# A change to a kernel

A Trainium2 kernel in raw Bass. Each change is traced through the code before it is run; then its result is given, and at the end why.

## The inputs

From the reference program:

~~~python
kernel_name = 'mk_seq_preln_d2_jaxref_r8_7bec94'
~~~

The reference program's inputs, by name, type and shape:

~~~text
L0_attn_hidden_states: float32 [2, 512, 256]
L0_attn_k_cache: float32 [2, 512, 16, 16]
L0_attn_v_cache: float32 [2, 512, 16, 16]
L0_attn_cos: float32 [2, 512, 16]
L0_attn_sin: float32 [2, 512, 16]
L0_attn_Wq: float32 [256, 256]
L0_attn_Wk: float32 [256, 256]
L0_attn_Wv: float32 [256, 256]
L0_attn_Wo: float32 [256, 256]
L0_attn_Wg: float32 [256, 256]
L0_attn_Wb: float32 [256, 16]
L0_attn_conv_wq: float32 [256, 4]
L0_attn_conv_wk: float32 [256, 4]
L0_attn_conv_wv: float32 [256, 4]
L0_attn_norm_w: float32 [16]
L0_ffn_gate_w: float32 [8, 256]
L0_ffn_expert_fc1: float32 [8, 176, 256]
L0_ffn_expert_fc2: float32 [8, 176, 256]
L0_ffn_expert_proj: float32 [8, 256, 176]
L0_ffn_shared_fc1: float32 [704, 256]
L0_ffn_shared_fc2: float32 [704, 256]
L0_ffn_shared_proj: float32 [256, 704]
L0_ffn_shared_gate_w: float32 [1, 256]
L1_attn_Wqkv: float32 [256, 2560]
L1_attn_Wo: float32 [2048, 256]
L1_ffn_gate_w: float32 [16, 256]
L1_ffn_w_gate: float32 [16, 176, 256]
L1_ffn_w_up: float32 [16, 176, 256]
L1_ffn_w_down: float32 [16, 256, 176]
~~~

## The kernel

This version passes the check below. Parts that the changes do not touch are left out, as marked.

~~~python
from contextlib import ExitStack
import numpy as np
import concourse.bass as bass
from concourse import mybir
P = 128
BATCH, SEQ, DIM = 2, 512, 256
TOK = BATCH * SEQ
NT = TOK // P
KD = DIM // P
HALF = TOK // 2
EPS = 1e-5
H0, D0, CONV = 16, 16, 4
# ... lines 13 to 15 left out
HQ, HKV, DH = 16, 2, 128
# ... lines 17 to 23 left out
MOE = [(8, 2, 176, 704), (16, 6, 176, 0)]
MOE_TILES = [-(-(e * f + s) // P) for e, k, f, s in MOE]
# ... lines 26 to 29 left out
NB = (TOK * MOE[0][1] + MOE[0][0] * (P - 1)) // P
WE = 2 * KD * MOE[0][2] + 2 * DIM
HR = P // 2
NP1 = -(-((HALF * MOE[1][1] + MOE[1][0] * (HR - 1)) // HR) // 2)
XW = DIM + MOE[1][0]
# ... lines 35 to 43 left out
        self.sem, self.n = sem, 0
# ... lines 45 to 47 left out
def build(nc, io):
    ctx = ExitStack()
    with ctx:
        def sb(name, shape, dt=F32):
            return ctx.enter_context(nc.sbuf_tensor(name, shape, dt))
        def sem(name):
            return ctx.enter_context(nc.semaphore(name))
        bank = [ctx.enter_context(nc.psum_tensor(f"bank{i}", [P, 512], F32)) for i in range(8)]
# ... lines 56 to 81 left out
        s_xres = Signal(sem("s_xres"))
# ... lines 83 to 86 left out
        ln_std, ln_xn, ln_tp, ln_xT = (sem(f"ln_{n}") for n in ("std", "xn", "tp", "xT"))
        class Norm:
            def dve(self, dve, arrived):
                for half in range(2):
# ... lines 91 to 102 left out
                    for n in range(half * 4, half * 4 + 4):
                        nc.vector.tensor_scalar(xn[:, n, :], x_sb[:, n, :], mv[:, n, 0:1], rstd[:, n:n + 1],
                                                ALU.subtract, ALU.mult).then_inc(ln_xn, 1)
# ... lines 106 to 109 left out
            def act_turn(self, act, half):
                for k in range(KD):
                    q = half * KD + k
                    act.wait_ge(ln_tp, q + 1)
                    nc.scalar.copy(xnT[:, k, half * HALF:(half + 1) * HALF], bank[q][:]).then_inc(ln_xT, 1)
            def pe_turn(self, pe, half):
                pe.wait_ge(ln_xn, 4 * (half + 1))
# ... lines 117 to 123 left out
        rest = make_rest(nc, io, sem, sb, arena, bank, dict(
# ... lines 125 to 127 left out
        attn0 = make_attn0(nc, io, sem, sb, arena, bank, rest, dict(
# ... lines 129 to 133 left out
        def _(sp):
            for j in range(2):
                sp.dma_start(x_sb[:, 2 * j:2 * j + 2, :], io["x"][:, 2 * j:2 * j + 2, :]).then_inc(s_x[j].sem, 16)
            sp.dma_start(ident[:], io["ident"]).then_inc(s_id.sem, 16)
            for j in range(2, 4):
                sp.dma_start(x_sb[:, 2 * j:2 * j + 2, :], io["x"][:, 2 * j:2 * j + 2, :]).then_inc(s_x[j].sem, 16)
            sp.dma_start(w0[:, 0:2], io["w0"][:, 0:2]).then_inc(s_wk.sem, 16)
            sp.dma_start(headmask[:], io["headmask"]).then_inc(s_cst.sem, 16)
            sp.dma_start(conv_w[:], io["conv_w"]).then_inc(s_cst.sem, 16)
            sp.wait_ge(s_id.sem, 16)
            sp.dma_start(w0[:, 2:5], io["w0"][:, 2:5]).then_inc(s_wr.sem, 16)
            for dst, name in consts:
                sp.dma_start(dst[:], io[name]).then_inc(s_const.sem, 16)
# ... lines 147 to 174 left out
def make_rest(nc, io, sem, sb, arena, bank, g):
# ... lines 176 to 178 left out
    s_xres, s_const, n_const = g["s_xres"], g["s_const"], g["n_const"]
    ln_st, ln_mv, ln_rs, ln_std, ln_xn, ln_tp, ln_xT = (
# ... lines 181 to 187 left out
    NGRP, NH = BATCH * HKV, BATCH * HQ
# ... lines 189 to 200 left out
    FE, HB = MOE[0][2], MOE[0][2] // 2
# ... lines 202 to 216 left out
    E1, K1, GU1 = MOE[1][0], MOE[1][1], 2 * KD * FE
    w1_dn = at(0, E1 * 2 * DIM)
    w1_gu = at(23296, E1 * GU1)
    xa = [at(o, 4 * XW).rearrange("p (t d) -> p t d", t=4) for o in (36812, 14600)]
# ... lines 221 to 225 left out
    NY = 18
    py = [at(8192 + DIM * i, DIM) for i in range(16)] + [at(20000 + DIM * i, DIM) for i in range(2)]
    wbg = at(20640, 2 * GU1).rearrange("p (r n) -> p r n", r=2)
    wbd = at(36812, 2 * 2 * DIM).rearrange("p (r n) -> p r n", r=2)
# ... lines 230 to 235 left out
    sidx1 = sb("sidx1", [P, 2, K1, 4], mybir.dt.int32)
    ridx = sb("ridx", [P, 2, NP1], mybir.dt.int32)
    tab1 = sb("tab1", [P, 2, 2, 2 * NP1], mybir.dt.int32)
    wk1 = sb("wk1", [P, 2, K1, 4])
    rows1 = [nc.dram_tensor(f"rows1_{h}", (NP1 * P, XW), F32, kind="Internal").ap() for h in range(2)]
# ... lines 241 to 260 left out
    class Scratch:
        def __init__(self, s, base):
            E, NE = MOE[s][0], MOE_GATES[s]
# ... lines 264 to 305 left out
    def cuts_of(s, i):
        E, _, F, _ = MOE[s]
# ... lines 308 to 328 left out
    for n in range(NH):
        if n in K_AT:
            order.append(f"k{K_AT[n]}")
        if n < NH - 1:
# ... lines 333 to 335 left out
    rot = {name: r for r, name in enumerate(order)}
# ... lines 337 to 343 left out
    s_wq = [sem(f"a1_wq{j}") for j in range(2)]
# ... lines 345 to 348 left out
    s_pl, s_pf, s_tab, s_zf, s_rows, s_we = (sem(f"ds_{n}") for n in ("pl", "pf", "tab", "zf", "rows", "we"))
    MK, PS, SX = (1, 4), (2, 5), (3, 6)
    ZF, SC = 16 * 5, 16 * 16
    n_we = 16 * (sum(len(cuts_of(0, i)) for i in range(SHARED)) + MOE[0][0])
    s_sy, s_cx = sem("ds_sy"), Signal(sem("ds_cx"))
    s_ga = [sem(f"ds_ga{e}") for e in range(3)]
# ... lines 355 to 361 stand in the diff
    s_ys, ys_0 = s_cb + s_st, NBL + NBL
    s_px, s_pxe, s_pgu, s_psi, s_pm, s_pt, s_pte, s_pyd, s_pye = (
        s_bx, s_bxe, s_bg, s_bsi, s_bm, s_bt, s_bte, s_bd, s_bye)
    n_we1 = n_we + 16 * (sum(len(cuts_of(1, i)) for i in range(MOE_TILES[1])) + E1)
    ZF1, SC1, R0 = ZF + 16 * 16, 16 * 4 * K1, 10
    p_x, p_gu, p_h, p_y = bank[2][:, 0:DIM], (bank[3], bank[4]), bank[5][:, 0:2 * P], bank[0][:, 0:DIM]
    p_pos = (bank[2], bank[1])
    class Rest:
        def ln_stats(self, dve, e):
            sl = 2 * (e % 4)
            dve.wait_ge(s_xres.sem, LN_RES[e])
            for i, n in enumerate(LN[e]):
                ln_st.by(nc.vector.bn_stats(stats[:, sl + i, :], x_sb[:, n, :]))
            dve.wait_ge(ln_st.sem, ln_st.n)
            for i in range(2):
                ln_mv.by(nc.vector.bn_aggr(mv[:, sl + i, :], stats[:, sl + i, :]))
        def ln_std(self, act, e):
            sl = 2 * (e % 4)
            act.wait_ge(ln_mv.sem, NT + 2 * e + 2)
            nc.scalar.activation(std[:, sl:sl + 2], mv[:, sl:sl + 2, 1], ACT.Sqrt, bias=eps_ln[:]).then_inc(ln_std, 1)
        def ln_norm(self, dve, e):
# ... lines 383 to 388 left out
            for i, n in enumerate(LN[e]):
                nc.vector.tensor_scalar(self.normed(e, n), x_sb[:, n, :], mv[:, sl + i, 0:1], rstd[:, sl + i:sl + i + 1],
                                        ALU.subtract, ALU.mult).then_inc(ln_xn, 1)
        def normed(self, e, n):
            return xn[:, n, :] if e < 8 else xa[n // 4][:, n % 4, 0:DIM]
        def ln_turn(self, pe, e):
            pe.wait_ge(ln_xn, NT + 2 * e + 2)
            for k in range(KD):
                for i, n in enumerate(LN[e]):
                    mm = nc.tensor.transpose(LN_BANK[e][:, (2 * k + i) * P:(2 * k + i + 1) * P],
                                             self.normed(e, n)[:, k * P:(k + 1) * P], ident[:])
            mm.then_inc(ln_tp, 1)
        def ln_evac(self, act, e):
# ... lines 402 to 409 left out
            nc.scalar.copy(dst, src).then_inc(ln_xT, 1)
        def logits(self, pe, r):
            s, need, bk = RT[r]
            NE = MOE_GATES[s]
            pe.wait_ge(ln_xT, 4 + need)
            for l in range(4):
                for k in range(KD):
                    c = r % 2 * HALF + l * P
                    mm = nc.tensor.matmul(bk[:, l * NE:(l + 1) * NE], xnT[:, k, c:c + P], rw[s][:, k, :],
                                          start=(k == 0), stop=(k == KD - 1), skip_group_check=True)
            mm.then_inc(s_lg, 1)
# ... lines 421 to 423 left out
        def route_a(self, dve, r):
            s, _, bk = RT[r]
            E, NE, c = MOE[s][0], MOE_GATES[s], scr[r]
            ps = bk[:, 0:4 * NE].rearrange("p (t e) -> p t e", e=NE)[:, :, 0:E]
            dve.wait_ge(s_lg, r + 1)
            self.step(dve, nc.vector.tensor_reduce(c.sm[:, 0, :], ps, AX.X, ALU.max))
            nc.vector.tensor_tensor(c.lg[:], ps, c.sm[:, 0, :].unsqueeze(2).to_broadcast([P, 4, E]),
                                    ALU.subtract).then_inc(s_sub, 1)
# ... lines 432 to 456 left out
        def route_b3(self, dve, r):
            s = RT[r][0]
            E, K, c, step = MOE[s][0], MOE[s][1], scr[r], self.step
            step(dve, nc.vector.tensor_reduce(c.lg[:], c.gt[:], AX.X, ALU.add))
            if s == 0:
                step(dve, nc.vector.tensor_scalar(dp.mk[:, r, :, :], c.lg[:], float(K), None, ALU.is_lt))
                nc.vector.tensor_reduce(dp.mks[:, r, :], dp.mk[:, r, :, :].rearrange("p t e -> p e t"), AX.X,
                                        ALU.add).then_inc(s_pl, 1)
                step(dve, nc.vector.tensor_scalar(c.sm[:, 2, :], c.sm[:, 2, :], 1.0, None, ALU.add))
                step(dve, nc.vector.reciprocal(c.cw[:, :, E], c.sm[:, 2, :]))
                return
            step(dve, nc.vector.tensor_scalar(c.mk, c.lg[:], float(K), None, ALU.is_lt))
            nc.vector.tensor_reduce(c.mks, c.mk.rearrange("p t e -> p e t"), AX.X, ALU.add).then_inc(s_pl, 1)
        def places1(self, pe, h):
            c, bk = scr[2 + h], p_pos[h]
            pe.wait_ge(s_pl, MK1[h])
            if h:
                pe.wait_ge(s_oT, 2 * NH)
            mm = nc.tensor.matmul(bk[:, 0:4 * E1], causal_t[:], c.mk.rearrange("p t e -> p (t e)"),
                                  start=True, stop=False, skip_group_check=True)
            for l in range(3):
                mm = nc.tensor.matmul(bk[:, E1 * (l + 1):4 * E1].rearrange("p (t e) -> p t e", e=E1), ones[:],
                                      c.mk[:, l:l + 1, :].to_broadcast([P, 3 - l, E1]),
                                      start=False, stop=(l == 2), skip_group_check=True)
            mm = nc.tensor.matmul(bk[:, 4 * E1:5 * E1], ones[:], c.mks, start=True, stop=True, skip_group_check=True)
            mm.then_inc(s_pf, 1)
        def pick(self, dve, c, src):
            for k in range(K1):
                ins = nc.vector.scalar_tensor_tensor(out=c.tk[:, k, :, :], in0=c.lg[:], scalar=float(k), in1=src,
# ... lines 486 to 488 left out
        def rows1_read(self, dve, h):
            dve.wait_ge(s_pf, 2 + h + 1)
            nc.vector.tensor_copy(scr[2 + h].pos_cnt, p_pos[h][:, 0:5 * E1]).then_inc(s_pl, 1)
        def rows1_index(self, dve, h):
            c, step = scr[2 + h], self.step
            bc = lambda a, n: a.unsqueeze(1).to_broadcast([P, E1, n])
            dve.wait_ge(s_pl, RD1[h])
            step(dve, nc.vector.tensor_tensor(c.over, c.cnt.unsqueeze(2).to_broadcast([P, E1, 8]), bc(c_edge1[:], 8), ALU.is_gt))
            step(dve, nc.vector.tensor_reduce(c.nb, c.over, AX.X, ALU.add))
            step(dve, nc.vector.tensor_tensor(c.prod, tri[1][:].rearrange("p (i j) -> p i j", i=E1), bc(c.nb, E1), ALU.mult))
            step(dve, nc.vector.tensor_reduce(c.cb, c.prod, AX.X, ALU.add))
            step(dve, nc.vector.tensor_scalar(c.dl, c.cb, float(HR), -1.0, ALU.mult, ALU.add))
            step(dve, nc.vector.tensor_tensor(c.pos, c.pos,
                                              c.dl.unsqueeze(1).to_broadcast([P, 4, E1]), ALU.add))
            nc.vector.scalar_tensor_tensor(out=xa[h][:, :, DIM:XW], in0=c.lg[:], scalar=float(HALF),
                                           in1=tokid[:].unsqueeze(2).to_broadcast([P, 4, E1]),
                                           op0=ALU.mult, op1=ALU.add).then_inc(s_pl, 1)
            self.pick(dve, c, c.pos)
            step(dve, nc.vector.tensor_reduce(c.sf, c.tk, AX.X, ALU.add))
            nc.vector.tensor_copy(sidx1[:, h], c.sf).then_inc(s_pl, 1)
# ... lines 509 to 513 left out
        def rows1_edges(self, dve, h):
            c, step = scr[2 + h], self.step
            for o in (0, NP1):
                s_r.by(nc.vector.tensor_tensor(c.ge[:, o:o + NP1, :], c_row1[:, o:o + NP1].unsqueeze(2).to_broadcast([P, NP1, E1]),
                                               c.dl.unsqueeze(1).to_broadcast([P, NP1, E1]), ALU.is_ge))
            dve.wait_ge(s_r.sem, s_r.n)
# ... lines 520 to 527 stand in the diff
                dve.wait_ge(s_zf, ZF1)
            for u in range(2):
                q = slice(u * HR, (u + 1) * HR)
                s_r.by(nc.vector.tensor_tensor(oh[h][q], ej[q, u, :].unsqueeze(2).to_broadcast([HR, NP1, E1]),
                                               c_exp1[q].unsqueeze(1).to_broadcast([HR, NP1, E1]), ALU.is_equal))
        def rows1_back(self, dve, h):
            c, step = scr[2 + h], self.step
            dve.wait_ge(s_r.sem, s_r.n)
            dve.wait_ge(s_ext, 16 * (h + 1))
            step(dve, nc.vector.tensor_tensor(oh[h], oh[h], ext[h], ALU.mult))
            step(dve, nc.vector.tensor_reduce(c.ej[:, 0:NP1], oh[h], AX.X, ALU.add))
            step(dve, nc.vector.scalar_tensor_tensor(out=c.ej[:, NP1:2 * NP1], in0=c.ej[:, 0:NP1], scalar=0.0, in1=c_none1[:],
                                                     op0=ALU.is_equal, op1=ALU.mult))
            nc.vector.tensor_tensor(ridx[:, h, :], c.ej[:, 0:NP1], c.ej[:, NP1:2 * NP1], ALU.add).then_inc(s_rx1, 1)
# ... lines 542 to 548 left out
        def pair_gate_up(self, pe, J, off):
            pe.wait_ge(s_pxe, NB + J + 1)
            if J < 2:
                pe.wait_ge(s_th, 3 * NH - 2 + J)
            else:
                pe.wait_ge(s_pm, NB + J - 1)
            if J == 0:
                pe.wait_ge(s_we, n_we1)
            pe.wait_ge(s_wbg, J + 1)
            wide = lambda w: w.rearrange("p (y k n) -> p k y n", y=2, k=KD)
            w = wide(w1_gu[:, bass.ds(off[0], GU1)]), wide(wbg[:, J % 2, :])
            for k in range(KD):
                for u in range(2):
                    mm = nc.tensor.matmul(p_gu[J % 2][u * HR:(u + 1) * HR, 0:2 * FE].rearrange("p (y n) -> p y n", y=2),
# ... lines 563 to 565 left out
        def pair_hidden(self, pe, J):
            pe.wait_ge(s_pm, NB + J + 1)
            if J:
                pe.wait_ge(s_pte, NB + J)
            else:
                pe.wait_ge(s_th, 3 * NH)
            for q in range(2):
                mm = nc.tensor.transpose(p_h[0:HB, q * P:(q + 1) * P], ph[:, J % 2, q * HB:(q + 1) * HB], ident[:])
            mm.then_inc(s_pt, 1)
        def pair_down(self, pe, J, off):
            pe.wait_ge(s_pte, NB + J + 1)
            if J == 0:
# ... lines 578 to 584 stand in the diff
                for u in range(2):
                    mm = nc.tensor.matmul(p_y[u * HR:(u + 1) * HR, :], phT[0:HB, J % 2, q, u * HR:(u + 1) * HR],
                                          w[u][:, q, :], start=(q == 0), stop=(q == 1), skip_group_check=True)
            mm.then_inc(s_pyd, 1)
# ... lines 589 to 596 stand in the diff
                act.wait_ge(s_pgu, NB + J - 1)
            elif J == 0:
# ... lines 599 to 612 stand in the diff
                eng.wait_ge(s_pgu, NB + J - 1)
            src = p_x.rearrange("p (k n) -> p k n", k=KD)
            if J < 2:
                nc.vector.tensor_copy(pxT[:, J % 2, :, :], src).then_inc(s_pxe, 1)
            else:
                nc.scalar.copy(pxT[:, J % 2, :, :], src).then_inc(s_pxe, 1)
        def pair_silu(self, act, J):
            act.wait_ge(s_pgu, NB + J + 1)
# ... lines 621 to 631 stand in the diff
            if J >= 2:
                dve.wait_ge(s_pt, NB + J - 1)
            nc.vector.tensor_tensor(ph[:, J % 2, :], ps_[:, J % 2, :], p_gu[J % 2][:, FE:2 * FE], ALU.mult).then_inc(s_pm, 1)
        def pair_h(self, dve, J):
            dve.wait_ge(s_pt, NB + J + 1)
# ... lines 637 to 653 stand in the diff
                pool.wait_ge(s_rx1, h + 1)
            if J and J % 4 == 0:
                pool.wait_ge(s_ret, RE0 + 16 * J)
            pool.wait_ge(s_pye, NB + J + 1)
            nc.gpsimd.indirect_dma_start(ret[h], bass.IndirectOffsetOnAxis(ap=ridx[:, h, j:j + 1], axis=0),
                                         py[J % NY], None).then_inc(s_ret, 16)
        def add_back(self, dve, h, i):
# ... lines 661 to 667 left out
            (s_cx if k < K1 - 1 else s_xres).by(ins)
        def places(self, pe, r):
            bk, E, o = bank[7], MOE[0][0], 32 * r
            pe.wait_ge(s_one, 4)
            pe.wait_ge(s_pl, MK[r])
            if r == 0:
                pe.wait_ge(s_xres.sem, 4)
# ... lines 675 to 689 left out
        def place_read(self, dve, r):
            dve.wait_ge(s_pf, r + 1)
            ps = bank[7][:, 32 * r:32 * r + 32].rearrange("p (t e) -> p t e", e=8)
            nc.vector.tensor_tensor(dp.pos[:, r, :, :], ps, c_base[:].unsqueeze(1).to_broadcast([P, 4, 8]),
                                    ALU.add).then_inc(s_pl, 1)
        def place_rows(self, dve, r):
            c, step = scr[r], self.step
            dve.wait_ge(s_pl, PS[r])
            for k in range(2):
                ins = nc.vector.scalar_tensor_tensor(out=dp.tk[:, k, :, :], in0=c.lg[:], scalar=float(k), in1=dp.pos[:, r, :, :],
# ... lines 700 to 703 left out
            nc.vector.tensor_copy(sidx[:, r, :, :], dp.sf).then_inc(s_pl, 1)
            for k in range(2):
                ins = nc.vector.scalar_tensor_tensor(out=dp.tk[:, k, :, :], in0=c.lg[:], scalar=float(k), in1=c.ex[:],
# ... lines 707 to 710 left out
        def block_table(self, dve):
# ... lines 712 to 727 left out
            nc.vector.tensor_scalar(tab[:, 0, :], dp.row, float(E * CAP // P), float(P), ALU.min, ALU.mult).then_inc(s_tab, 1)
            nc.vector.tensor_scalar(tab[:, 1, :], dp.ej, float(E - 1), float(WE), ALU.min, ALU.mult).then_inc(s_tab, 1)
        def place_back(self, dve):
# ... lines 731 to 742 left out
            nc.vector.tensor_scalar(gidx[:], dp.gf, 1.0, None, ALU.subtract).then_inc(s_tab, 1)
# ... lines 744 to 752 left out
        def block_gate_up(self, pe, j, off):
            pe.wait_ge(s_bxe, j + 1)
            if j == 0:
                pe.wait_ge(s_we, n_we)
# ... lines 757 to 785 left out
        def block_x(self, act, j):
# ... lines 787 to 789 left out
            nc.scalar.copy(xgT[:, j % 2, :, :], b_x[:, 0:DIM].rearrange("p (k n) -> p k n", k=KD)).then_inc(s_bxe, 1)
        def block_silu(self, act, j):
# ... lines 792 to 794 left out
            nc.scalar.activation(bs[:, j % 2, :], b_gu[j % 2][:, 0:FE], ACT.Silu).then_inc(s_bsi, 1)
        def block_y(self, act, j):
# ... lines 797 to 799 left out
            nc.scalar.copy(yo[:, j % 3, :], b_yb[:, 0:DIM]).then_inc(s_bye, 1)
# ... lines 801 to 803 left out
        def block_mul(self, dve, j):
# ... lines 805 to 808 left out
            nc.vector.tensor_tensor(bh[:, j % 2, :], bs[:, j % 2, :], b_gu[j % 2][:, FE:2 * FE], ALU.mult).then_inc(s_bm, 1)
        def block_h(self, dve, j):
# ... lines 811 to 813 left out
            nc.vector.tensor_copy(bhT[0:HB, j % 2, :, :], b_h[0:HB, 0:2 * P].rearrange("p (q n) -> p q n", q=2)).then_inc(s_bte, 1)
# ... lines 815 to 820 left out
        def add_rows(self, dve, q):
# ... lines 822 to 834 left out
            s_xres.by(ins)
        def load_gu(self, sp, L):
            if L >= NW:
                sp.wait_ge(s_pu, LAST[L - NW] + 1)
            sp.dma_start(w_gu[:, L % NW, :], io["w_gu0"][SHARED + L % T0]).then_inc(s_wt[L % NW], 16)
        def load_dn(self, sp, L):
            if L >= NW:
                sp.wait_ge(s_pd, LAST[L - NW] + 1)
            sp.dma_start(w_dn[:, L % NW, :], io["w_dn0"][SHARED + L % T0]).then_inc(s_wt[L % NW], 16)
        def load_gu1(self, sp, i):
            for a, b, e in cuts_of(1, i):
                dst = w1_gu[:, e * GU1:(e + 1) * GU1].rearrange("p (q n) -> p q n", n=FE)
                sp.dma_start(dst[:, :, i * P + a - e * FE:i * P + b - e * FE],
                             io["w_gu1"][i].rearrange("p (q n) -> p q n", n=P)[:, :, a:b]).then_inc(s_we, 16)
        def load_dn1(self, sp, e):
            back = io["w_dn1"].rearrange("i p d -> (i p) d")
            dst = w1_dn[0:HB, e * 2 * DIM:(e + 1) * 2 * DIM].rearrange("p (q d) -> p q d", q=2)
            sp.dma_start(dst, back[e * FE:(e + 1) * FE, :].rearrange("(q p) d -> p q d", p=HB)).then_inc(s_we, 16)
        def load_rows(self, sp, J):
            h, j = J // NP1, J % NP1
            if j == 0:
                sp.wait_ge(s_rows, SC + SC1 * (h + 1))
# ... lines 857 to 862 stand in the diff
                sp.dma_start(ys[k], ret[h][1 + k * HALF:1 + (k + 1) * HALF, :].rearrange("(t p) d -> p t d", p=P)).then_inc(s_ys[k], 16)
        def sp(self, sp, attn0):
            sp.wait_ge(attn0.s_ft, 8)
            for L in range(NW):
# ... lines 867 to 870 left out
            for q in range(5):
                sp.dma_start(rows_in.rearrange("(a p) d -> p a d", p=P)[:, 13 * q:13 * q + 13, :], zeros).then_inc(s_zf, 16)
            sp.wait_ge(attn0.s_xyd, 16)
            sp.wait_ge(attn0.s_xy, 16)
            for i in range(SHARED):
                for a, b, e in cuts_of(0, i):
                    o = e * WE + i * P + a - e * FE
                    dst = w_all[:, e * WE:e * WE + 2 * KD * FE].rearrange("p (q n) -> p q n", n=FE)
                    sp.dma_start(dst[:, :, i * P + a - e * FE:i * P + b - e * FE],
                                 io["w_gu0"][i].rearrange("p (q n) -> p q n", n=P)[:, :, a:b]).then_inc(s_we, 16)
            back = io["w_dn0"].rearrange("i p d -> (i p) d")
            for e in range(MOE[0][0]):
                dst = w_all[0:HB, e * WE + 2 * KD * FE:(e + 1) * WE].rearrange("p (q d) -> p q d", q=2)
                sp.dma_start(dst, back[e * FE:(e + 1) * FE, :].rearrange("(q p) d -> p q d", p=HB)).then_inc(s_we, 16)
            sp.dma_start(cosT, io["cosT"]).then_inc(s_cs, 16)
            sp.dma_start(sinT, io["sinT"]).then_inc(s_cs, 16)
            sp.dma_start(wkv, io["wkv"]).then_inc(s_cs, 16)
            for h in range(2):
                sp.dma_start(wq[:, h], io["wq1"][h]).then_inc(s_wq[h], 16)
                sp.dma_start(wo[:, h], io["wo1"][h]).then_inc(s_wo[h], 16)
# ... lines 891 to 893 left out
            sp.wait_ge(s_rows, SC)
            sp.wait_ge(s_tab, 2)
            for j in range(NB):
                if j >= 3:
                    sp.wait_ge(s_bx, j - 2)
                row = sp.value_load(tab[0:1, 0, j:j + 1], min_val=0, max_val=MOE[0][0] * CAP)
                sp.dma_start(xg[:, j % 3, :], rows_in[bass.ds(row, P), :]).then_inc(s_cb[j % 3], 16)
# ... lines 901 to 908 left out
            for n in range(NH):
                if n < NH - 2:
                    sp.wait_ge(s_q, n + 1)
                    sp.dma_start(wq[:, n % 2], io["wq1"][(n + 2) % HQ]).then_inc(s_wq[n % 2], 16)
                if 1 <= n < NH - 1:
                    sp.wait_ge(s_y, n)
                    sp.dma_start(wo[:, (n + 1) % 2], io["wo1"][(n + 1) % HQ]).then_inc(s_wo[(n + 1) % 2], 16)
                if n == 2:
                    sp.wait_ge(s_xres.sem, 8)
# ... lines 918 to 920 left out
                    self.load_gu1(sp, n - 2)
                if 4 <= n < 4 + E1:
                    self.load_dn1(sp, n - 4)
                if 2 <= n < 18:
# ... lines 925 to 933 stand in the diff
                if J == NP1 + 18:
                    self.load_back(sp, 0)
            sp.wait_ge(s_xres.sem, 16)
            sp.dma_start(io["out"][:, 0:4, :], x_sb[:, 0:4, :]).then_inc(s_out, 16)
            self.load_back(sp, 1)
            for q in range(2):
                sp.wait_ge(s_xres.sem, 18 + 2 * q)
                sp.dma_start(io["out"][:, 4 + 2 * q:6 + 2 * q, :], x_sb[:, 4 + 2 * q:6 + 2 * q, :]).then_inc(s_out, 16)
            sp.wait_ge(s_out, 48)
        def pool(self, pool):
# ... lines 944 to 951 left out
            pool.wait_ge(s_zf, ZF)
            for r in range(2):
                pool.wait_ge(s_pl, SX[r])
                pool.wait_ge(ln_xn, NT + 4 * r + 4)
                for l in range(4):
                    if l == 2 or (l == 0 and r == 1):
                        pool.wait_ge(s_rows, 16 * (8 * r + 2 * l))
                    for k in range(2):
                        nc.gpsimd.indirect_dma_start(rows_in, bass.IndirectOffsetOnAxis(ap=sidx[:, r, k, l:l + 1], axis=0),
                                                     xn[:, l // 2 * 4 + 2 * r + l % 2, :], None).then_inc(s_rows, 16)
            pool.wait_ge(s_tab, 3)
            for j in range(3):
                pool.wait_ge(s_st[j], NBL[j])
            for n in range(NT):
# ... lines 966 to 968 left out
                elif n == 6:
                    pool.wait_ge(s_ga[2], 64)
                for k in range(2):
                    nc.gpsimd.indirect_dma_start((xn, xg1)[k][:, n, :], None, rows_out,
                                                 bass.IndirectOffsetOnAxis(ap=gidx[:, r, k, 2 * b + u:2 * b + u + 1], axis=0)
                                                 ).then_inc(s_ga[min(n // 2, 2)], 16)
            pool.memset(v[:, :, :, DH:DH + 1], 1.0).then_inc(s_one, 1)
            for tile, pattern, base, mult in ((tokid, [[P, 4]], 1, 1), (c_edge1, [[HR, 8]], 0, 0), (c_row1, [[1, 2 * NP1]], 0, 0),
                                              (c_exp1, [[1, E1]], 0, 0), (c_none1, [[P, NP1]], K1 * HALF + 1, 1)):
# ... lines 978 to 980 left out
            for n in range(NH):
                pool.wait_ge(s_ex, n + 1)
                for o, gap in ((0, 512), (P_OFF[3], P)):
# ... lines 984 to 994 stand in the diff
        def gate(self, pe, M, attn0):
            half, i, c0, n, L = IT[M]
            cols = slice(half * HALF + c0, half * HALF + c0 + n)
# ... lines 998 to 1002 left out
            elif M == F0B:
                self.done(pe, F0B - 1)
            elif M == F0B + 1:
                pe.wait_ge(s_bm, NB - 1)
            elif M == F0B + 2:
                pe.wait_ge(s_bm, NB)
            elif M == F0B + 3:
                pe.wait_ge(s_bye, NB)
            elif M > F0B:
                self.done(pe, M - 4)
            elif M:
# ... lines 1014 to 1030 left out
        def down(self, pe, M, attn0):
# ... lines 1032 to 1035 left out
            elif M == F0H1:
                pe.wait_ge(s_tab, 2)
                pe.wait_ge(s_pl, PS[1])
# ... lines 1039 to 1059 left out
        def queries(self, pe, n):
            b = n // HQ
            pe.wait_ge(s_wq[n % 2], 16 * (n // 2 + 1))
# ... lines 1063 to 1066 left out
        def project(self, pe, n):
            first = n % HQ == 0
            pe.wait_ge(s_oT, n * 2 + 2)
            pe.wait_ge(s_wo[n % 2], 16 * (n // 2 + 1))
            if n == 0:
                pe.wait_ge(s_rot, rots("k1"))
                pe.wait_ge(s_ve, 2)
            elif first:
                pe.wait_ge(s_xres.sem, 10)
            for t in range(KT):
                mm = nc.tensor.matmul(b_y[t // 2][:, (t % 2) * DIM:(t % 2 + 1) * DIM],
                                      oT[:, t * P:(t + 1) * P], wo[:, n % 2, :],
                                      start=first and t % 2 == 0, stop=True, skip_group_check=True)
            mm.then_inc(s_y, 1)
        def turn(self, pe, n):
            for pair in range(2):
                pe.wait_ge(s_on, n * 2 + 1 + pair)
                for t in range(2):
                    o = (pair * 2 + t) * P
                    mm = nc.tensor.transpose(b_o[pair][:, t * P:(t + 1) * P], on[:, o:o + P], ident[:])
                mm.then_inc(s_tp, 1)
        def pe(self, pe, attn0):
# ... lines 1089 to 1109 left out
            pe.wait_ge(s_tab, 2)
            expert = lambda j: pe.value_load(tab[0:1, 1, j:j + 1], min_val=0, max_val=(MOE[0][0] - 1) * WE)
            off = [expert(j) for j in range(3)]
# ... lines 1113 to 1152 left out
            for n in range(NH):
# ... lines 1154 to 1161 left out
                if n == 18:
                    self.ln_turn(pe, 8)
                if n == 19:
                    self.ln_turn(pe, 9)
                if n == 20:
                    self.logits(pe, 2)
                if n == 24:
                    self.places1(pe, 0)
# ... lines 1170 to 1172 left out
                for sbank, kts in enumerate([[0], [1, 3], [2]]):
# ... lines 1174 to 1181 left out
                if n:
                    self.turn(pe, n - 1)
# ... lines 1184 to 1195 left out
                if n == 24:
                    pe.wait_ge(s_pl, RD1[0])
                if n < NH - 1:
# ... lines 1199 to 1201 left out
                if n:
                    self.project(pe, n - 1)
                else:
                    self.values(pe, 1, b_y[1])
                if n == NH - 1:
# ... lines 1207 to 1215 left out
                            mm = nc.tensor.matmul(b_o[pair][:, t * (DH + 1):(t + 1) * (DH + 1)],
                                                  pr[:, o:o + P], v[:, grp, kt, :],
                                                  start=(kt == 0), stop=(kt == qb))
                    mm.then_inc(s_pv, 1)
# ... lines 1220 to 1244 stand in the diff
            if F0B <= M:
                act.wait_ge(s_pu, M + 1)
            else:
                act.wait_ge(s_pg, M + 1)
# ... lines 1249 to 1254 left out
        def v_evac(self, act, grp, src):
            act.wait_ge(s_v, grp + 1)
            nc.scalar.copy(v[:, grp, :, 0:DH], src[:].rearrange("p (k d) -> p k d", k=KT)).then_inc(s_ve, 1)
        def act(self, act, attn0):
# ... lines 1259 to 1300 left out
            for n in range(NH):
# ... lines 1302 to 1311 left out
                for sbank, w in enumerate((512, 512, 256)):
# ... lines 1313 to 1321 left out
                if n == NH - 2:
# ... lines 1323 to 1332 left out
            self.pair_silu(act, 0)
            for J in range(2 * NP1):
                if J + 2 < 2 * NP1:
                    self.pair_copy_gu(act, J + 2)
# ... lines 1337 to 1353 stand in the diff
            dve.wait_ge(s_pu, M + 1)
            if M >= 3:
                dve.wait_ge(s_pd, M - 2)
            nc.vector.tensor_tensor(hh[:, M % 3, 0:n], sg[:, M % 2, 0:n], ring(M)[1][:, 0:n], ALU.mult).then_inc(s_h, 1)
        def residual(self, dve, n, src):
            xv = x_sb[:, n:n + 2, :].rearrange("p t c -> p (t c)")
            s_xres.by(nc.vector.tensor_tensor(xv, xv, src[:], ALU.add))
# ... lines 1361 to 1369 left out
        def turned(self, dve, n):
            if n:
                dve.wait_ge(s_y, n)
            for pair in range(2):
                dve.wait_ge(s_tp, n * 2 + 1 + pair)
                nc.vector.tensor_copy(oT[:, pair * 2 * P:(pair + 1) * 2 * P], b_o[pair][:, 0:2 * P]).then_inc(s_oT, 1)
        def dve(self, dve, attn0):
            dve.wait_ge(s_const.sem, n_const)
            attn0.fin_ss(dve, 3)
            self.ln_stats(dve, 2)
            attn0.fin_ri(dve, 3)
            self.route_b1(dve, 0)
            for M in range(F0B):
                if M == 2:
                    attn0.fin_res(dve, 3)
                    self.ln_stats(dve, 3)
# ... lines 1386 to 1390 left out
                if M == 1:
                    self.route_b3(dve, 0)
                if M == 2:
# ... lines 1394 to 1396 left out
                    self.route_a(dve, 1)
                    self.route_b1(dve, 1)
                    self.route_b2(dve, 1)
                    self.route_b3(dve, 1)
# ... lines 1401 to 1414 left out
            for M in range(F0B, F0END):
                self.mul(dve, M)
                if M == F0END - 5:
                    self.add_rows(dve, 0)
                    self.ln_stats(dve, 4)
# ... lines 1420 to 1423 left out
                if M == F0END - 3:
                    self.add_rows(dve, 1)
                    self.ln_stats(dve, 5)
# ... lines 1427 to 1437 left out
            for n in range(NH):
# ... lines 1439 to 1441 left out
                if n == 20:
                    self.route_a(dve, 2)
                if n == 24:
                    self.rows1_read(dve, 0)
                if n:
                    self.turned(dve, n - 1)
                if n < NH - 1:
                    dve.wait_ge(s_q, n + 2)
                    dve.wait_ge(s_sc, n * 3 + 3)
                    self.rotate(dve, f"q{n + 1}", b_q, qr)
                if n == HQ:
                    dve.wait_ge(s_y, HQ)
# ... lines 1454 to 1459 stand in the diff
                for pair in range(2):
                    dve.wait_ge(s_pv, n * 2 + 1 + pair)
                    o = b_o[pair][:, 0:2 * (DH + 1)].rearrange("p (t d) -> p t d", t=2)
# ... lines 1463 to 1471 left out
                if n == 1:
                    self.ln_stats(dve, 6)
                    self.ln_stats(dve, 7)
# ... lines 1475 to 1477 left out
                if n == 16:
                    self.ln_stats(dve, 8)
                    self.ln_stats(dve, 9)
# ... lines 1481 to 1487 left out
                if n == 23:
                    self.route_b3(dve, 2)
# ... lines 1490 to 1493 left out
                if n == 26:
                    self.rows1_edges(dve, 0)
                if n == 27:
                    self.rows1_table(dve, 0)
                if n == 28:
                    self.rows1_owner(dve, 0)
# ... lines 1500 to 1545 stand in the diff
def make_attn0(nc, io, sem, sb, arena, bank, rest, g):
    xnT, xn, ident, headmask, w0, wo0, conv_w, norm_w = (
        g[n] for n in ("xnT", "xn", "ident", "headmask", "w0", "wo0", "conv_w", "norm_w"))
    x_sb, s_xres, s_wk, s_wr, s_cst, s_const, n_const, ln_xT = (
        g[n] for n in ("x_sb", "s_xres", "s_wk", "s_wr", "s_cst", "s_const", "n_const", "ln_xT"))
    def at(off, n):
        assert off + n <= ARENA
        return arena[:, off:off + n]
    rt = at(0, 4096).rearrange("p (n h x) -> p n h x", n=NT, h=H0)
# ... lines 1555 to 1706 left out
    class Attn0:
# ... lines 1708 to 1717 left out
        def pe(self, pe):
# ... lines 1719 to 1904 left out
            for c in range(NCH):
# ... lines 1906 to 1942 left out
                if c == 24:
                    pe.wait_ge(s_xres.sem, 2)
# ... lines 1945 to 1952 left out
        def fin_turn(self, pe, t):
            pe.wait_ge(s_fy, 2 * t + 2)
            if t:
                pe.wait_ge(s_xres.sem, t)
# ... lines 1957 to 1971 left out
        def act(self, act):
# ... lines 1973 to 2028 left out
            nc.scalar.copy(wul[:], bank[3][:, 0:P]).then_inc(s_wul, 1)
# ... lines 2030 to 2046 left out
            for u in range(8):
                act.wait_ge(s_kqm, u + 1)
                nc.scalar.copy(kq[:, u, :], bank[6 + u % 2][:]).then_inc(s_kqe, 1)
# ... lines 2050 to 2094 left out
            def xye(i):
# ... lines 2096 to 2101 left out
                nc.scalar.copy(xy_x(i), xy_from(i, 0)).then_inc(s_xya, 1)
# ... lines 2103 to 2156 left out
        def act_turn(self, act, t):
            act.wait_ge(s_ftt, t + 1)
            nc.scalar.copy(fyt, b_fin[:]).then_inc(s_fte, 1)
        def pool(self, pool):
            pool.memset(place[:], 0.0).then_inc(s_pz, 1)
            pool.wait_ge(g["ln_xn"], 8)
# ... lines 2163 to 2264 left out
        def dve(self, dve):
            def taps(q):
# ... lines 2267 to 2270 left out
                for tap in range(CONV - 1):
                    back = CONV - 1 - tap
# ... lines 2273 to 2471 left out
def layouts(inp):
# ... lines 2473 to 2487 left out
    for s in range(2):
        if f"ffn{s}" not in STAGES:
            continue
        E, K, F, S = MOE[s]
        NE, T = MOE_GATES[s], MOE_TILES[s]
# ... lines 2493 to 2496 left out
        owner = np.minimum(np.arange(T * P) // F, NE - 1)
# ... lines 2498 to 2529 left out
def kernel(**inputs):
# ... lines 2531 to 2534 left out
    io = {n: nc.dram_tensor(f"in_{n}", a.shape, mybir.dt.from_np(a.dtype), kind="ExternalInput").ap()
          for n, a in arrays.items()}
    io["out"] = nc.dram_tensor("out_x", (P, NT, DIM), F32, kind="ExternalOutput").ap()
# ... lines 2538 to 2541 left out
~~~

## The check

Each version is built for the chip and then run in the instruction-level simulator with its race detector on. The run must end, and the outputs must be finite and agree with the reference within bounds. A version can fail by a data race, a semaphore race, a deadlock, NaN or inf, wrong values, a read of memory that it has not written, or a refusal by the build. The simulator fills memory that was never written with NaN and refuses most reads of bytes that still belong to an earlier tile.

## Change 1, to the kernel above

~~~diff
--- before.py
+++ after.py
@@ -355,7 +355,8 @@
     s_st = [sem(f"bl_st{j}") for j in range(3)]
     s_bx, s_bxe, s_bg, s_bsi, s_bm, s_bt, s_bte, s_bd, s_bye = (
         sem(f"bl_{n}") for n in ("x", "xe", "g", "si", "m", "t", "te", "d", "ye"))
-    s_ext, s_rx1, s_wbg, s_wbd = sem("r1_ext"), sem("r1_rx"), sem("p1_wbg"), sem("p1_wbd")
+    s_ext, s_rx1, s_wbg = sem("r1_ext"), sem("r1_rx"), sem("p1_wbg")
+    s_wbd, wbd_0 = s_wq, (8 * NH, 8 * NH)
     MK1, RD1, DI1 = ((SX[1] + i, SX[1] + i + 4) for i in (1, 2, 4))
     s_xl, xl_0 = s_wt, [32 * len(range(r, NL0, NW)) for r in range(NW)]
     s_ret, RE0 = s_ga[0], 64
@@ -520,8 +521,11 @@
         def rows1_table(self, dve, h):
             c, step = scr[2 + h], self.step
             step(dve, nc.vector.tensor_reduce(c.ej, c.ge, AX.X, ALU.add))
-            for y, w in enumerate((GU1, 2 * DIM)):
-                nc.vector.tensor_scalar(tab1[:, h, y, :], c.ej, float(E1 - 1), float(w), ALU.min, ALU.mult).then_inc(s_tab, 1)
+            nc.vector.tensor_scalar(tab1[:, h, 0, :], c.ej, float(E1 - 1), float(GU1), ALU.min, ALU.mult).then_inc(s_tab, 1)
+            for u, w in enumerate((2 * DIM, FE)):
+                nc.vector.tensor_scalar(tab1[:, h, 1, :].rearrange("p (j u) -> p u j", u=2)[:, u, :],
+                                        c.ej.rearrange("p (j u) -> p u j", u=2)[:, u, :], float(E1 - 1), float(w),
+                                        ALU.min, ALU.mult).then_inc(s_tab, 1)
         def rows1_owner(self, dve, h):
             ej = scr[2 + h].ej.rearrange("p (j u) -> p u j", u=2)
             if h == 0:
@@ -578,7 +582,7 @@
                 pe.wait_ge(s_oT, 2 * NH)
             else:
                 pe.wait_ge(s_pye, NB + J)
-            pe.wait_ge(s_wbd, J + 1)
+            pe.wait_ge(s_wbd[J % 2], wbd_0[J % 2] + 16 * (J // 2 + 1))
             two = lambda w: w.rearrange("p (q n) -> p q n", q=2)
             w = two(w1_dn[0:HB, bass.ds(off[1], 2 * DIM)]), two(wbd[0:HB, J % 2, :])
             for q in range(2):
@@ -589,8 +593,9 @@
         def owner(self, eng, J, u, y):
             h, q = J // NP1, 2 * (J % NP1) + u
             if q == u:
-                eng.wait_ge(s_tab, 3 + 2 * (h + 1))
-            return eng.value_load(tab1[0:1, h, y, q:q + 1], min_val=0, max_val=(E1 - 1) * (GU1, 2 * DIM)[y])
+                eng.wait_ge(s_tab, 3 + 3 * (h + 1))
+            step = (GU1, (2 * DIM, FE)[u])[y]
+            return eng.value_load(tab1[0:1, h, y, q:q + 1], min_val=0, max_val=(E1 - 1) * step)
         def pair_copy_gu(self, act, J):
             off = self.owner(act, J, 1, 0)
             if J >= 2:
@@ -599,14 +604,6 @@
                 act.wait_ge(s_qr, len(order))
                 act.wait_ge(s_we, n_we1)
             nc.scalar.copy(wbg[:, J % 2, :], w1_gu[:, bass.ds(off, GU1)]).then_inc(s_wbg, 1)
-        def pair_copy_dn(self, dve, J):
-            off = self.owner(dve, J, 1, 1)
-            if J >= 2:
-                dve.wait_ge(s_pyd, NB + J - 1)
-            elif J == 0:
-                dve.wait_ge(s_rows, SC + SC1)
-                dve.wait_ge(s_we, n_we1)
-            nc.vector.tensor_copy(wbd[0:HB, J % 2, :], w1_dn[0:HB, bass.ds(off, 2 * DIM)]).then_inc(s_wbd, 1)
         def pair_x(self, eng, J):
             eng.wait_ge(s_px, NB + J + 1)
             if J >= 2:
@@ -621,11 +618,11 @@
             if J >= 2:
                 act.wait_ge(s_pm, NB + J - 1)
             nc.scalar.activation(ps_[:, J % 2, :], p_gu[J % 2][:, 0:FE], ACT.Silu).then_inc(s_psi, 1)
-        def pair_y(self, act, J):
-            act.wait_ge(s_pyd, NB + J + 1)
+        def pair_y(self, dve, J):
+            dve.wait_ge(s_pyd, NB + J + 1)
             if J >= NY:
-                act.wait_ge(s_ret, RE0 + 64 * ((J - NY) // 4 + 1))
-            nc.scalar.copy(py[J % NY], p_y).then_inc(s_pye, 1)
+                dve.wait_ge(s_ret, RE0 + 64 * ((J - NY) // 4 + 1))
+            nc.vector.tensor_copy(py[J % NY], p_y).then_inc(s_pye, 1)
         def pair_mul(self, dve, J):
             dve.wait_ge(s_psi, NB + J + 1)
             dve.wait_ge(s_pgu, NB + J + 1)
@@ -637,17 +634,16 @@
             if J >= 2:
                 dve.wait_ge(s_pyd, NB + J - 1)
             nc.vector.tensor_copy(phT[0:HB, J % 2, :, :], p_h[0:HB, :].rearrange("p (q n) -> p q n", q=2)).then_inc(s_pte, 1)
-        def send_rows(self, pool, h, groups):
-            for g in groups:
-                if g == 0:
-                    pool.wait_ge(s_pl, DI1[h])
-                    pool.wait_ge(ln_xn, NT + 20 + 4 * h)
-                    pool.wait_ge(s_zf, ZF1)
-                else:
-                    pool.wait_ge(s_rows, SC + SC1 * h + 64 * g)
-                for i in range(4 * g, 4 * g + 4):
-                    nc.gpsimd.indirect_dma_start(rows1[h], bass.IndirectOffsetOnAxis(ap=sidx1[:, h, i % K1, i // K1:i // K1 + 1], axis=0),
-                                                 xa[h][:, i // K1, :], None).then_inc(s_rows, 16)
+        def send_rows(self, pool, h, lo, hi):
+            if lo == 0:
+                pool.wait_ge(s_pl, DI1[h])
+                pool.wait_ge(ln_xn, NT + 20 + 4 * h)
+                pool.wait_ge(s_zf, ZF1)
+            else:
+                pool.wait_ge(s_rows, SC + SC1 * h + 16 * lo)
+            for i in range(lo, hi):
+                nc.gpsimd.indirect_dma_start(rows1[h], bass.IndirectOffsetOnAxis(ap=sidx1[:, h, i % K1, i // K1:i // K1 + 1], axis=0),
+                                             xa[h][:, i // K1, :], None).then_inc(s_rows, 16)
         def send_back(self, pool, J):
             h, j = J // NP1, J % NP1
             if j == 0:
@@ -857,6 +853,13 @@
             if J >= NW:
                 sp.wait_ge(s_px, NB + J - NW + 1)
             sp.dma_start(xr[:, J % NW, :], rows1[h][j * P:(j + 1) * P, 0:DIM]).then_inc(s_xl[J % NW], 16)
+        def load_dn_pair(self, sp, J):
+            off = self.owner(sp, J, 1, 1)
+            if J >= 2:
+                sp.wait_ge(s_pyd, NB + J - 1)
+            back = io["w_dn1"].rearrange("i p d -> (i p) d")
+            sp.dma_start(wbd[0:HB, J % 2, :].rearrange("p (q d) -> p q d", q=2),
+                         back[bass.ds(off, FE), :].rearrange("(q p) d -> p q d", p=HB)).then_inc(s_wbd[J % 2], 16)
         def load_back(self, sp, h):
             sp.wait_ge(s_ret, RE0 + 16 * (h + 1) * NP1)
             for k in range(K1):
@@ -925,9 +928,12 @@
                     h, q = (n - 2) // 8, (n - 2) % 8
                     sp.dma_start(rows1[h].rearrange("(a p) d -> p a d", p=P)[:, 4 * q:4 * q + 4, :],
                                  zr.unsqueeze(1).to_broadcast([P, 4, XW])).then_inc(s_zf, 16)
-            for J in range(2 * NP1):
-                self.load_rows(sp, J)
-                if J % NP1 == 1:
+            for J in range(2 * NP1 + 4):
+                if J < 2 * NP1:
+                    self.load_rows(sp, J)
+                if J >= 4:
+                    self.load_dn_pair(sp, J - 4)
+                if J in (1, NP1 + 1):
                     h = J // NP1
                     sp.wait_ge(s_qr, len(order))
                     sp.dma_start(ext[h], rows1[h].rearrange("(j p) d -> p j d", p=P)[:, :, DIM:XW]).then_inc(s_ext, 16)
@@ -984,11 +990,12 @@
                     blocks = pr[:, o:o + 2 * gap].rearrange("p (a n) -> p a n", a=2)[:, :, 0:P]
                     nc.gpsimd.tensor_tensor(blocks, blocks, causal_t[:].unsqueeze(1).to_broadcast([P, 2, P]),
                                             ALU.mult).then_inc(s_p, 1)
-                if 25 <= n < 31:
-                    self.send_rows(pool, 0, (n - 25,))
+                if 25 <= n < 30:
+                    self.send_rows(pool, 0, 5 * (n - 25), min(5 * (n - 24), 4 * K1))
             for J in range(2 * NP1):
                 if J == R0:
-                    self.send_rows(pool, 1, range(K1))
+                    for t in range(4):
+                        self.send_rows(pool, 1, t * K1, (t + 1) * K1)
                 self.send_back(pool, J)
         def done(self, eng, M):
             eng.wait_ge(s_h, M + 1)
@@ -1220,25 +1227,27 @@
             for J in range(2 * NP1):
                 if J + 2 < 2 * NP1:
                     self.pair_turn(pe, J + 2)
+                if J:
+                    self.pair_hidden(pe, J - 1)
+                if J == 4:
+                    pe.wait_ge(s_xres.sem, 12)
+                    self.ln_turn(pe, 10)
+                    self.ln_turn(pe, 11)
+                if J == 1:
+                    self.turn(pe, NH - 1)
+                if J == 5:
+                    self.logits(pe, 3)
+                if J == 11:
+                    self.places1(pe, 1)
+                if J == 2:
+                    self.project(pe, NH - 1)
                 if J + 1 < 2 * NP1:
                     self.pair_gate_up(pe, J + 1, offs[J + 1])
                 if J + 3 < 2 * NP1:
                     offs.append(owners(J + 3))
-                self.pair_hidden(pe, J)
                 if J:
                     self.pair_down(pe, J - 1, offs[J - 1])
-                if J == 0:
-                    self.turn(pe, NH - 1)
-                if J == 1:
-                    self.project(pe, NH - 1)
-                if J == 5:
-                    pe.wait_ge(s_xres.sem, 12)
-                    self.ln_turn(pe, 10)
-                    self.ln_turn(pe, 11)
-                if J == 6:
-                    self.logits(pe, 3)
-                if J == 12:
-                    self.places1(pe, 1)
+            self.pair_hidden(pe, 2 * NP1 - 1)
             self.pair_down(pe, 2 * NP1 - 1, offs[2 * NP1 - 1])
         def silu(self, act, M):
             n = IT[M][3]
@@ -1337,17 +1346,14 @@
                     self.pair_x(act, J + 2)
                 if J + 1 < 2 * NP1:
                     self.pair_silu(act, J + 1)
-                if J:
-                    self.pair_y(act, J - 1)
-                if J == 3:
+                if J == 2:
                     self.ln_std(act, 10)
                     self.ln_std(act, 11)
-                if J == 5:
+                if J == 4:
                     self.ln_evac(act, 10)
                     self.ln_evac(act, 11)
-                if J == 6:
+                if J == 5:
                     self.exps(act, 3)
-            self.pair_y(act, 2 * NP1 - 1)
         def mul(self, dve, M):
             n = IT[M][3]
             dve.wait_ge(s_silu, M + 1)
@@ -1454,6 +1460,7 @@
                     self.residual(dve, 0, b_y[0])
                     self.residual(dve, 2, b_y[1])
                 if n == NH - 1:
+                    self.rows1_back(dve, 0)
                     self.pair_x(dve, 0)
                     self.pair_x(dve, 1)
                     self.pair_mul(dve, 0)
@@ -1500,46 +1507,48 @@
             for J in range(2 * NP1):
                 if J + 1 < 2 * NP1:
                     self.pair_mul(dve, J + 1)
-                self.pair_h(dve, J)
-                self.pair_copy_dn(dve, J)
-                if J == 0:
-                    self.turned(dve, NH - 1)
-                if J == 1:
-                    self.rows1_back(dve, 0)
+                if J:
+                    self.pair_h(dve, J - 1)
                 if J == 2:
                     dve.wait_ge(s_y, NH)
                     self.residual(dve, 4, b_y[0])
                     self.residual(dve, 6, b_y[1])
+                if J:
+                    self.pair_y(dve, J - 1)
+                if J == 1:
+                    self.turned(dve, NH - 1)
+                if J == 2:
                     self.ln_stats(dve, 10)
+                    self.ln_stats(dve, 11)
                 if J == 3:
-                    self.ln_stats(dve, 11)
-                if J == 4:
                     self.ln_norm(dve, 10)
                     self.ln_norm(dve, 11)
+                if J == 5:
+                    self.route_a(dve, 3)
                 if J == 6:
-                    self.route_a(dve, 3)
-                if J == 7:
                     self.route_b1(dve, 3)
-                if J == 9:
+                if J == 8:
                     self.route_b2(dve, 3)
+                if J == 10:
+                    self.route_b3(dve, 3)
                 if J == 11:
-                    self.route_b3(dve, 3)
-                if J == 12:
                     self.rows1_read(dve, 1)
                     self.rows1_index(dve, 1)
                 if J == 13:
                     self.rows1_weights(dve, 1)
-                if J == 14:
+                if J == 15:
                     self.rows1_edges(dve, 1)
-                if J == 15:
+                if J == 16:
                     self.rows1_table(dve, 1)
-                if J == 16:
+                if J == 17:
                     self.rows1_owner(dve, 1)
                 if J == NP1 + 2:
                     self.rows1_back(dve, 1)
                 if NP1 + 20 <= J < 2 * NP1:
                     for i in range(2 * (J - NP1 - 20), 2 * (J - NP1 - 19)):
                         self.add_back(dve, 0, i)
+            self.pair_h(dve, 2 * NP1 - 1)
+            self.pair_y(dve, 2 * NP1 - 1)
             for i in range(4 * K1):
                 self.add_back(dve, 1, i)
     return Rest()
~~~

### Trace

1. Hunks in diff order.
- `s_wbd` becomes `s_wq`, with bases (256, 256).
- `rows1_table` makes three `s_tab` increments, with a separate row scale for u=1.
- `pair_down` waits on `s_wbd[J % 2]`.
- `owner` waits on 3+3(h+1).
- `pair_copy_dn` is removed.
- `pair_y` moves from ACT to DVE (bank[0] to `py`).
- `send_rows` takes lo/hi.
- `load_dn_pair` on SP fills `wbd` from DRAM, and the SP loop becomes 2·NP1+4 trips.
- Pool sends five scatters per trip for n=25..29, and four sets of six at J==R0.
- The PE loop is reordered: `pair_hidden(J-1)`, `turn` at 1, `project` at 2.
- ACT loses `pair_y`, and its steps move one trip earlier.
- DVE runs `rows1_back(0)` at n=31; its J loop is reordered.

2. Constants. NH=32. NP1: (3072+1008)//64=63, halved upward is 32, so there are 64 pairs. NB=3064//128=23. SC=256, SC1=384.

3. Does the reused `s_wq` carry the right base? The two opening loads give 16 to each semaphore. The 30 loads for n<30 give 15·16=240 to each. The sum is 256 = 8·NH. Could a new increment meet a wait in `queries`? SP reaches `load_dn_pair(0)` at J=4, after `sp.wait_ge(s_qr, len(order))` at J=1. The last rotation follows `dve.wait_ge(s_q, n + 2)` for q31, so the `queries` waits have already been met. Each parity has one load in flight, because J>=2 waits on `s_pyd`. Closed.

4. Is the SP write to `wbd` safe? `wbd` is 36812..37836, inside `xa[0]` at 36812..37900. The removed block waited on s_rows ≥ SC+SC1 and on s_we. SP's `load_rows(0)` holds `sp.wait_ge(s_rows, SC + SC1 * (h + 1))` = 640, so the scatters from `xa[0]` have landed. The s_we wait concerned the read of `w1_dn`, which this path no longer reads. For J>=2, s_pyd ≥ 23+J-1 means `pair_down(J-2)` is complete, which is the slot's last reader. Closed.

5. Are the table and bounds right? The steps are 512 for u=0 and FE=176 for u=1. The largest row is 15·176=2640, and 2640+176=2816=22·128, the rows in `w_dn1`. q=2j+u matches "(j u)". s_tab goes 3, 6, 9, as `owner` waits. The destination is 88 partitions by 2 by 256, and so is the source.

6. Scatters. lo runs 0, 5, 10, 15, 20 and the last hi is min(25, 24)=24. All 24 go out, and 24·16=384=SC1. For h=1 the ranges are 0-6, 6-12, 12-18, 18-24. Counts agree.

7. Can `rows1_back(dve, 0)` at n=31 block for ever? It waits on s_ext ≥ 16. SP issues that load at J=1, after s_rows 640 and s_qr. Pool's last scatters follow its n=29 trip, and the last query rotation is issued by DVE at n=30. Nothing printed makes these wait on later DVE work. Closed on the printed lines.

8. SP loop against the pipeline. `load_dn_pair(J')` stands at trip J'+4, behind `load_rows(J'+4)`, which needs `pair_turn(J'+4-NW)`. PE issues `pair_turn(J'+3)` before `pair_down(J')`, so NW>=1 suffices. At trip 32 SP waits for the second half's rows. Those need Pool J=10 and DVE J=11, both far earlier. No cycle here.

9. PE, first trips of the new loop:
- J=0: `pair_turn(2)`, `pair_gate_up(1)`, owners.
- J=1: `pair_turn(3)`, `pair_hidden(0)`, `turn(31)`, `pair_gate_up(2)`, owners, then `pair_down(0)`.
- J=2: `pair_turn(4)`, `pair_hidden(1)`, `project(31)`, and on.
`pair_down(0)` waits s_pte ≥ 24, then `if J == 0:` `pe.wait_ge(s_oT, 2 * NH)`, that is 64, then `s_wbd[0]` ≥ 272.

10. DVE, first trips:
- J=0: `pair_mul(1)` only.
- J=1: `pair_mul(2)`, `pair_h(0)`, `pair_y(0)`, then `if J == 1: self.turned(dve, NH - 1)`.
`pair_y(0)` begins with `dve.wait_ge(s_pyd, NB + J + 1)` = 24. That increment is the `mm.then_inc(s_pyd, 1)` of `pair_down(0)`; the block phase supplies only 23.

11. Does anything else bring s_oT to 64? The printed incrementer is `turned`, twice per call. In the head loop `if n: self.turned(dve, n - 1)` runs for n-1 = 0..30, which gives 62. The last two come from `turned(31)`, which now stands after `pair_y(0)` on the DVE queue. `project(n)` waits on n·2+2, which confirms the numbering: 64 belongs to head 31. So PE at `pair_down(0)` needs 64, holds it at 62, and DVE at `pair_y(0)` needs the s_pyd that this PE instruction would give.

12. Could order within a queue save it? The Trainium skill states that VectorE's queue is strict FIFO and that matmuls complete in program order, so `turned(31)` cannot overtake the blocked wait. In the old code `pair_y` sat on ACT, and DVE ran `turned(31)` in trip 0 with no s_pyd wait in front, which is why the cycle is new. Before the stall, `turn(31)` on PE can run, since it needs only s_on; it does not raise s_oT.

13. Remaining places, briefly. The DVE write of `py` from bank[0] has one PSUM input and a float32 SBUF output, which is legal. `pair_y(33)` needs 16 send-backs, before the point where the second half's `s_rx1` is needed. `residual(4)` in DVE trip 2 waits on s_y 32 from `project(31)` in PE trip 2, ahead of `pair_down(1)`; that order fits. ACT's `ln_std(10)` at J=2 waits for DVE's stats of trip 2, also reachable but for the earlier stop.

14. Forecast: the counts, addresses and reused semaphore hold. The cycle between `pair_y(0)` and `pair_down(0)` through s_oT=64 and s_pyd=24 is met on every schedule. No printed fault comes before it, so the run should stall there.

Verdict before the run: it deadlocks (chance of passing: 3 in 100).

### Result

The version deadlocked.

~~~text
DeadlockException: Deadlock detected!
simulate(): machine quiescent with 6 timeline(s) still parked — deadlock:
  Core 0: PE waits for DVE, DVE waits for PE.
  Core 0: PE is stuck at I-9519 (EventSemaphore, just before kernel.py:590): a1_oT (Sem155) is 62 and must be >= 64. DVE I-15420 (TensorCopy, kernel.py:1381) would add 1, but comes 2 instructions after I-15417, where DVE is stuck; 1 more instruction would add to it.
  Core 0: DVE is stuck at I-15417 (TensorCopy, kernel.py:625): bl_d (Sem179) is 23 and must be >= 24. PE I-9533 (Matmult, kernel.py:590) would add 1, but comes 6 instructions after I-9519, where PE is stuck; 63 more instructions would add to it.
  Core 0: SP is stuck at I-16305 (FusedRegOps, just before kernel.py:861): bl_d (Sem179) is 23 and must be >= 24. PE I-9533 (Matmult, kernel.py:590) would add 1, but comes 6 instructions after I-9519, where PE is stuck; 63 more instructions would add to it.
  Core 0: PL is stuck at I-2336 (RegisterMove, just before kernel.py:654): bl_ye (Sem180) is 23 and must be >= 24. DVE I-15417 (TensorCopy, kernel.py:625) would add 1, but DVE is stuck at it; 63 more instructions would add to it.
  Core 0: ACT is stuck at I-4077 (EventSemaphore, just before kernel.py:615): bl_x (Sem172) is 27 and must be >= 28. PE I-9537 (Matmult, kernel.py:551) would add 1, but comes 9 instructions after I-9519, where PE is stuck; 59 more instructions would add to it.
~~~

## Trying a fix

Steps 9 to 11 found it: PE stands in `pair_down(0)` with a1_oT (`s_oT`) at 62 of 64, and DVE in `pair_y(0)` with bl_d (`s_pyd`) at 23 of 24. The repair tried here puts `turned(dve, NH - 1)` ahead of `pair_y(0)`.

~~~diff
--- before.py
+++ after.py
@@ -1514,8 +1514,8 @@
                     self.residual(dve, 4, b_y[0])
                     self.residual(dve, 6, b_y[1])
+                if J == 1:
+                    self.turned(dve, NH - 1)
                 if J:
                     self.pair_y(dve, J - 1)
-                if J == 1:
-                    self.turned(dve, NH - 1)
                 if J == 2:
                     self.ln_stats(dve, 10)
~~~

PE issues `turn(31)` before `pair_gate_up(2)`, whose result DVE's `pair_mul(2)` already awaits, so `turned(31)` can run and bring `s_oT` to 64. `pair_down(0)` then releases `pair_y(0)`, and the SP, Pool and ACT stalls follow from it. No count or address changes. The risk is a fault the stall hid: an arena overlap at `py` or `xa[1]`, or an order that left-out lines need. The later trips printed show no cycle. Chance of passing: 85 in 100.

The patched version passed the check.

The run confirms that moving `turned(31)` ahead of `pair_y(0)` is enough; the patched version was not run on a chip. It cures the fault and gives up no part of the change. It adds no wait: `pair_y(0)` now stands behind `turned(31)`, whose increments `pair_down(0)` needs in any case. The tail's other hunks passed together, so the run proves none of them alone. No other printed place needs the same repair.

## Why change 1 failed

The rule: on an in-order engine, an instruction that supplies an increment must not stand behind a wait that only the receiver of that increment can satisfy, and only after it has received it. It comes from the code's waits plus in-order issue. The Trainium skill (its TensorE page) gives strict FIFO for VectorE and program order for matmuls, so a chip would hang too (not run). Before the change ACT carried the `pair_y` wait, which left `turned(31)` free on DVE.

The trace in hindsight. Steps 10 and 11 decided it and hold. Step 1 is wrong in a detail: Pool sends five scatters in each trip for n=25 to 28 and four at n=29, as the range 20 to 24 in step 6 shows.

Step 7 rested partly on left-out lines (`s_qr`'s increments); the message settles it for that run, since DVE is stuck later, at `pair_y(0)`, so `rows1_back(0)` did not block. Step 3 counted the printed `s_wq` loads, and steps 8 and 13 argued mostly about later trips that the failing run did not reach. The patched version keeps the `s_wq` base, the SP loop and every other hunk, and ends correctly in the simulator. The trace named no second fault, and the run showed none.

To carry over. When an evacuation moves from one in-order engine to another, run the receiving queue's first trips and check that no one-off step behind its new wait supplies a semaphore that the awaited producer itself needs.
